# Bank assignment and PE/Activation issue order for the transposes, values and gates in `invert`

A Trainium2 kernel in raw Bass, reviewed for correctness before it was run.

## The reference

~~~python
import numpy as np
import jax
import jax.numpy as jnp
def _softmax(x, axis=-1):
    return jax.nn.softmax(x, axis=axis)
def _gelu(x):
    return jax.nn.gelu(x, approximate=True)
def _silu(x):
    return jax.nn.silu(x)
def _sigmoid(x):
    return jax.nn.sigmoid(x)
def _layernorm(x, axis=-1, eps=1e-05):
    m = jnp.mean(x, axis=axis, keepdims=True)
    v = jnp.var(x, axis=axis, keepdims=True)
    return (x - m) / jnp.sqrt(v + eps)
def _scatter_add(tgt, idx, src, axis=0):
    return tgt.at[idx].add(src)
def _segment_sum(src, seg, n):
    return jax.ops.segment_sum(src, seg, n)
kernel_name = 'mk_macaron_d1_jaxref_r4_a06285'
def setup_inputs(seed: int=0):
    np.random.seed(seed)
    _w = jnp.asarray
    def _L0_attn_setup():
        import jax, jax.numpy as jnp
        import numpy as np
        B, N, D, H = (2, 512, 256, 8)
        HD = D // H
        EPS = 1e-06
        def _interleave(a, b):
            return jnp.stack([a, b], axis=2).reshape(a.shape[0], 2 * a.shape[1], a.shape[2], a.shape[3])
        def _l2norm(x):
            return x / jnp.sqrt(jnp.sum(x * x, axis=-1, keepdims=True) + EPS)
        def _dense_rnn(x, Wq, Wk, Wv, Wf1, Wf2, Wbeta, Wog1, Wog2, norm_w, Wo):
            b, n, d = x.shape
            q = jax.nn.silu(x @ Wq)
            k = jax.nn.silu(x @ Wk)
            v = jax.nn.silu(x @ Wv)
            f = x @ Wf1 @ Wf2
            log_f = jax.nn.log_sigmoid(f)
            beta = jax.nn.sigmoid(x @ Wbeta) * 2.0
            shp = (b, n, H, HD)
            q, k, v, log_f = (t.reshape(shp) for t in (q, k, v, log_f))
            k = _l2norm(k)
            k_ = -beta[..., None] * k
            zero = jnp.zeros(shp, x.dtype)
            gk = _interleave(log_f, zero)
            a = _interleave(k_ * jnp.exp(log_f), k_)
            bb = _interleave(k, k)
            kk = _interleave(zero, k)
            vv = _interleave(zero, v)
            qq = _interleave(zero, q)
            seq = tuple((jnp.moveaxis(t, 1, 0) for t in (gk, a, bb, kk, vv, qq)))
            S0 = jnp.zeros((b, H, HD, HD), x.dtype)
            def step(S, inp):
                g, a_t, b_t, k_t, v_t, q_t = inp
                bS = jnp.einsum('bhk,bhkv->bhv', b_t, S)
                S = jnp.exp(g)[..., None] * S + a_t[..., None] * bS[:, :, None, :] + k_t[..., None] * v_t[:, :, None, :]
                o = jnp.einsum('bhk,bhkv->bhv', q_t, S)
                return (S, o)
            _, o = jax.lax.scan(step, S0, seq)
            o = jnp.moveaxis(o, 0, 1)[:, 1::2]
            out = o.reshape(b, n, d)
            gate = x @ Wog1 @ Wog2
            y = out * jax.nn.sigmoid(gate)
            yh = y.reshape(b, n, H, HD)
            yh = yh / jnp.sqrt(jnp.mean(yh * yh, axis=-1, keepdims=True) + EPS)
            y = yh.reshape(b, n, d) * norm_w
            return y @ Wo
        key = jax.random.key(seed)
        ks = jax.random.split(key, 11)
        std = 0.02
        w = lambda k, shape: jax.random.normal(k, shape, dtype=jnp.float32) * std
        return {'x': jax.random.normal(ks[0], (B, N, D), dtype=jnp.float32), 'Wq': w(ks[1], (D, D)), 'Wk': w(ks[2], (D, D)), 'Wv': w(ks[3], (D, D)), 'Wf1': w(ks[4], (D, HD)), 'Wf2': w(ks[5], (HD, D)), 'Wbeta': w(ks[6], (D, H)), 'Wog1': w(ks[7], (D, HD)), 'Wog2': w(ks[8], (HD, D)), 'norm_w': jnp.ones((D,), dtype=jnp.float32), 'Wo': w(ks[9], (D, D))}
    _L0_attn_in = _L0_attn_setup()
    def _L0_ffn_setup():
        import jax, jax.numpy as jnp
        import numpy as np
        TOPK = 2
        key = jax.random.key(seed)
        k0, k1, k2, k3 = jax.random.split(key, 4)
        B, S, H, I, E = (4, 512, 256, 512, 8)
        return {'hidden_states': jax.random.normal(k0, (B, S, H), dtype=jnp.float32), 'w1': jax.random.normal(k1, (E, 2 * I, H), dtype=jnp.float32) * 0.02, 'w2': jax.random.normal(k2, (E, H, I), dtype=jnp.float32) * 0.02, 'router_w': jax.random.normal(k3, (E, H), dtype=jnp.float32) * 0.02}
    _L0_ffn_in = _L0_ffn_setup()
    _d = {'L0_attn_x': _L0_attn_in['x'], 'L0_attn_Wq': _L0_attn_in['Wq'], 'L0_attn_Wk': _L0_attn_in['Wk'], 'L0_attn_Wv': _L0_attn_in['Wv'], 'L0_attn_Wf1': _L0_attn_in['Wf1'], 'L0_attn_Wf2': _L0_attn_in['Wf2'], 'L0_attn_Wbeta': _L0_attn_in['Wbeta'], 'L0_attn_Wog1': _L0_attn_in['Wog1'], 'L0_attn_Wog2': _L0_attn_in['Wog2'], 'L0_attn_norm_w': _L0_attn_in['norm_w'], 'L0_attn_Wo': _L0_attn_in['Wo'], 'L0_ffn_w1': _L0_ffn_in['w1'], 'L0_ffn_w2': _L0_ffn_in['w2'], 'L0_ffn_router_w': _L0_ffn_in['router_w']}
    _x0 = _d['L0_attn_x']
    _d['L0_attn_x'] = jax.random.normal(jax.random.fold_in(jax.random.key(seed), 1), (4, 1024, 256), dtype=_x0.dtype)
    del _x0
    return _d
def reference(L0_attn_x, L0_attn_Wq, L0_attn_Wk, L0_attn_Wv, L0_attn_Wf1, L0_attn_Wf2, L0_attn_Wbeta, L0_attn_Wog1, L0_attn_Wog2, L0_attn_norm_w, L0_attn_Wo, L0_ffn_w1, L0_ffn_w2, L0_ffn_router_w):
    def _L0_attn_ref(x, Wq, Wk, Wv, Wf1, Wf2, Wbeta, Wog1, Wog2, norm_w, Wo):
        import jax, jax.numpy as jnp
        import numpy as np
        B, N, D, H = (2, 512, 256, 8)
        HD = D // H
        EPS = 1e-06
        def _interleave(a, b):
            return jnp.stack([a, b], axis=2).reshape(a.shape[0], 2 * a.shape[1], a.shape[2], a.shape[3])
        def _l2norm(x):
            return x / jnp.sqrt(jnp.sum(x * x, axis=-1, keepdims=True) + EPS)
        def _dense_rnn(x, Wq, Wk, Wv, Wf1, Wf2, Wbeta, Wog1, Wog2, norm_w, Wo):
            b, n, d = x.shape
            q = jax.nn.silu(x @ Wq)
            k = jax.nn.silu(x @ Wk)
            v = jax.nn.silu(x @ Wv)
            f = x @ Wf1 @ Wf2
            log_f = jax.nn.log_sigmoid(f)
            beta = jax.nn.sigmoid(x @ Wbeta) * 2.0
            shp = (b, n, H, HD)
            q, k, v, log_f = (t.reshape(shp) for t in (q, k, v, log_f))
            k = _l2norm(k)
            k_ = -beta[..., None] * k
            zero = jnp.zeros(shp, x.dtype)
            gk = _interleave(log_f, zero)
            a = _interleave(k_ * jnp.exp(log_f), k_)
            bb = _interleave(k, k)
            kk = _interleave(zero, k)
            vv = _interleave(zero, v)
            qq = _interleave(zero, q)
            seq = tuple((jnp.moveaxis(t, 1, 0) for t in (gk, a, bb, kk, vv, qq)))
            S0 = jnp.zeros((b, H, HD, HD), x.dtype)
            def step(S, inp):
                g, a_t, b_t, k_t, v_t, q_t = inp
                bS = jnp.einsum('bhk,bhkv->bhv', b_t, S)
                S = jnp.exp(g)[..., None] * S + a_t[..., None] * bS[:, :, None, :] + k_t[..., None] * v_t[:, :, None, :]
                o = jnp.einsum('bhk,bhkv->bhv', q_t, S)
                return (S, o)
            _, o = jax.lax.scan(step, S0, seq)
            o = jnp.moveaxis(o, 0, 1)[:, 1::2]
            out = o.reshape(b, n, d)
            gate = x @ Wog1 @ Wog2
            y = out * jax.nn.sigmoid(gate)
            yh = y.reshape(b, n, H, HD)
            yh = yh / jnp.sqrt(jnp.mean(yh * yh, axis=-1, keepdims=True) + EPS)
            y = yh.reshape(b, n, d) * norm_w
            return y @ Wo
        return _dense_rnn(x, Wq, Wk, Wv, Wf1, Wf2, Wbeta, Wog1, Wog2, norm_w, Wo)
    def _L0_ffn_ref(hidden_states, w1, w2, router_w):
        import jax, jax.numpy as jnp
        import numpy as np
        TOPK = 2
        orig_shape = hidden_states.shape
        H = orig_shape[-1]
        E = w1.shape[0]
        I = w2.shape[-1]
        dtype = hidden_states.dtype
        x = hidden_states.reshape(-1, H)
        gating = x @ router_w.T
        probs = jax.nn.softmax(gating.astype(jnp.float32), axis=-1)
        topk_weights, selected_experts = jax.lax.top_k(probs, TOPK)
        topk_weights = topk_weights.astype(dtype)
        out = jnp.zeros_like(x)
        for e in range(E):
            ew = jnp.sum(topk_weights * (selected_experts == e), axis=-1, keepdims=True)
            h = x @ w1[e].T
            gate = jax.nn.silu(h[:, :I])
            y = h[:, I:] * gate @ w2[e].T
            out = out + y * ew
        return out.reshape(orig_shape)
    x = L0_attn_x
    x = x + 0.5 * _L0_ffn_ref(_layernorm(x, axis=-1), L0_ffn_w1, L0_ffn_w2, L0_ffn_router_w)
    x = x + _L0_attn_ref(_layernorm(x, axis=-1), L0_attn_Wq, L0_attn_Wk, L0_attn_Wv, L0_attn_Wf1, L0_attn_Wf2, L0_attn_Wbeta, L0_attn_Wog1, L0_attn_Wog2, L0_attn_norm_w, L0_attn_Wo)
    x = x + 0.5 * _L0_ffn_ref(_layernorm(x, axis=-1), L0_ffn_w1, L0_ffn_w2, L0_ffn_router_w)
    return x
_drawn_inputs = setup_inputs
def setup_inputs(seed=0):
    import zlib
    import numpy as np
    out = dict(_drawn_inputs(seed))
    spreads = {'L0_attn_norm_w': (1.0, 0.2)}
    factors = {'L0_attn_Wf1': 8.0,
     'L0_attn_Wf2': 8.0,
     'L0_attn_Wbeta': 23.453,
     'L0_attn_Wog1': 8.0,
     'L0_attn_Wog2': 8.0,
     'L0_ffn_w1': 8.0,
     'L0_ffn_w2': 8.0,
     'L0_ffn_router_w': 8.0}
    for name, (base, spread) in spreads.items():
        noise = np.random.default_rng([zlib.crc32(name.encode()), seed]).standard_normal(out[name].shape)
        drawn = base * np.exp(spread * noise) if base else spread * noise
        out[name] = jnp.asarray(drawn.astype(out[name].dtype))
    for name, factor in factors.items():
        out[name] = (out[name] * factor).astype(out[name].dtype)
    return out
~~~

## The kernel before

This version failed with a data race:

~~~text
PsumBankConflict: PSUM bank conflict (core 0): Activation READ(at_bank4) and the earlier PE WRITE(at_bank4) both use PSUM bank 4, partitions 0-31, and nothing orders them: the earlier instruction is PE instruction #2620 and engine Activation is only synchronized with PE instructions through #2598. Two engines may not access one 2048-byte PSUM bank within the same 32-partition quadrant at the same time, reads included and whether or not their bytes overlap (here partitions 0-127 on PE and 0-127 on Activation): the bank is one single-ported RAM per partition and the hardware does not arbitrate. On trn2 the NEFF runs to completion and NRT reports TRAINIUM_NC_ERROR_TYPE_PSUM_COLLISION (NRT_EXEC_COMPLETED_WITH_ERR, code 1004), a colliding read can return corrupted data and a colliding Activation or DVE write is mostly dropped; measured for every pairing of a PE write, an Activation read or write and a DVE read or write in one block, clean across quadrants and across banks. Order the two with a semaphore wait, or put them on different banks. (neuron-cc's scheduler fences such pairs, in a pass concourse does not run; Tile serializes the accesses to each PSUM bank.)
Prior Instruction I-5528 :  PE Matmult out=[dt.float32@at_bank4_set:[[512, 128], [1, 512]]] in=[dt.float32@at_gt_set+1024:[[2048, 128], [1, 512]], dt.float32@at_wv_set+256:[[512, 128], [1, 128]]] start_tensor_calc=False stop_tensor_calc=True tile_size=(128, 128) tile_position=(0, 0)  update:S[pass_val]++1
[cut]
~~~

Parts that the change does not touch are left out, as marked.

~~~python
import numpy as np
from contextlib import ExitStack
from dataclasses import dataclass
import concourse.bass as bass
from concourse import mybir
F32 = mybir.dt.float32
I32 = mybir.dt.int32
U32 = mybir.dt.uint32
ALU = mybir.AluOpType
ACT = mybir.ActivationFunctionType
AX = mybir.AxisListType
P = 128
BATCH, SEQ, DIM = 4, 1024, 256
TOKENS = BATCH * SEQ
KCH = DIM // P
EXPERTS, INNER, TOPK = 8, 512, 2
TILES = TOKENS // P
ICH = INNER // P
LN_EPS = 1e-5
SLOTS = TOKENS * TOPK // P + EXPERTS - 1
PAIRS = SLOTS // 2
assert SLOTS == 2 * PAIRS + 1
SPARE_TILES = EXPERTS - 1
AHEAD = 10
READY = 4
ROOM = TOKENS + P
XS_SPARE = EXPERTS * ROOM
XS_ROWS = XS_SPARE + SPARE_TILES * P
XW = DIM + 4
SUM_ROWS = TOKENS + P
GROUPS = 4
GT = TOKENS // P // GROUPS
LEAD, CHOSEN = 2, GROUPS - 1
HEADS, HD = 8, 32
HQ = P // HD
CHAINS = (HEADS // HQ) * BATCH
RANK = 32
EPS = 1e-6
CT = 16
SUB = 2 * CT
UN = 16
PT = CT * UN
PASSES = SEQ // PT
GS = CT + 1
LEVELS = (8, 4, 2, 1)
LW, RW = 16, 24
LOW, PAIR = 3, 2
FE = 12 * CT // 2
E_OFF = [0]
for _T in LEVELS[:LOW]:
    E_OFF.append(E_OFF[-1] + UN * (8 // _T) * (2 * _T + 1))
HS = 33 * SUB
FG = 2 * RANK + HEADS
# ... lines 54 to 91 left out
CONSTS = {"ident": P, "lower": P, "ones": P, "row": 64 + 2 * EXPERTS + TOKENS // P + SLOTS, "part": 1 + GT, "headsum": P, "headcol": HD}
SHARED = sum(w for n, w in CONSTS.items() if not n.startswith("head"))
# ... lines 94 to 116 left out
class Routing(Counting):
    def __init__(self, table, lasting, sb, sem, banks, rw, ident, rows, slot_u):
        super().__init__(lasting, sem("r_own"))
        self.rw, self.ident, self.lower = rw, ident, lasting["lower"]
# ... lines 121 to 191 left out
    def rank_vector(self, dve, g):
# ... lines 193 to 204 left out
        link(dve.tensor_reduce(r.rank[:, :, :], cube(r.beats), AX.X, ALU.add))
        dve.tensor_scalar(r.both[:, :, :], r.rank[:, :, :], float(TOPK), None, ALU.is_lt).then_inc(r.s_both, 1)
    def pick_vector(self, dve, g):
        r = self
# ... lines 209 to 252 left out
    def std_scalar(self, act, g):
        act.wait_ge(self.s_var, g + 1)
        act.activation(self.rstd[:, :], self.var[:, :], ACT.Ln).then_inc(self.s_ln, 1)
        act.wait_ge(self.s_ln, g + 1)
        act.activation(self.rstd[:, :], self.rstd[:, :], ACT.Exp, scale=-0.5).then_inc(self.s_std, 1)
    def turn_scalar(self, act, g, std=None, spare=None):
        r = self
# ... lines 260 to 273 left out
    def gate_tensor(self, pe, g, counts=None):
        r, b = self, g % len(self.rows)
        def gate(i):
            n = GT * g + i
            pe.wait_ge(r.s_xt, n + 1)
# ... lines 279 to 317 left out
    def count_tensor(self, pe, g):
# ... lines 319 to 322 left out
        flat = r.both[:, :, :].rearrange("p i e -> p (i e)")
        pe.matmul(r.p_c[g][0], r.lower[:, :], flat, start=True, stop=True).then_inc(r.s_cnt, 1)
        pe.matmul(r.p_c[g][1], r.ones[:, :], flat, start=True, stop=True).then_inc(r.s_cnt, 1)
def scatter(pool, rows, slot_u, xs, s_scat, tiles=range(GT)):
    for i in tiles:
        for c in range(TOPK):
            pool.indirect_dma_start(xs, bass.IndirectOffsetOnAxis(ap=slot_u[:, c, i:i + 1], axis=0), rows[:, i, :], None).then_inc(s_scat, 16)
class Table:
# ... lines 331 to 389 left out
    def rest_entries_vector(self, dve, r):
# ... lines 391 to 396 left out
        link(dve.tensor_scalar(rest, rest, t.used[0:1, 0:1], float(t.full), ALU.add, ALU.subtract))
        dve.tensor_copy(t.tile[:, t.full:SLOTS], rest).then_inc(t.s_tab, 1)
    def tail_rows(self, sp, e, empty, xs, s):
        if e == 0:
# ... lines 401 to 407 left out
def ffn_first(nc, tag, x_in, x1, a, xs, pool_sems):
    with ExitStack() as ctx:
        sems = []
        def sb(name, shape, dt=F32):
            return ctx.enter_context(nc.sbuf_tensor(f"{tag}_{name}", shape, dt))
        def sem(name):
            sems.append(ctx.enter_context(nc.semaphore(f"{tag}_{name}")))
            return sems[-1]
        psum = [ctx.enter_context(nc.psum_tensor(f"{tag}_bank{i}", [P, 512], F32)) for i in range(8)]
# ... lines 417 to 480 left out
        def first_gpsimd(pool):
            pool.wait_ge(s_cst, 16 * 2)
            table.empty(pool, empty, lasting["part"][:, 0:1])
            for g in range(LEAD):
                pool.wait_ge(r.s_rows, g + 1)
                scatter(pool, r.rows[g], r.slot_u[g], xs, pool_sems["scat"])
            pool.wait_ge(s_copy, 16 * BATCH * GROUPS)
        spent = [t[:, :, :].rearrange("p i d -> p (i d)") for t in x[0:LEAD]]
        ahead = [spent[m % LEAD][:, m // LEAD * XW:(m // LEAD + 1) * XW] for m in range(AHEAD)]
# ... lines 490 to 494 left out
def ffn_second(nc, tag, a, table, x2, out, xs, pool_sems):
    with ExitStack() as ctx:
        sems = []
        def sb(name, shape, dt=F32):
            return ctx.enter_context(nc.sbuf_tensor(f"{tag}_{name}", shape, dt))
        def sem(name):
            sems.append(ctx.enter_context(nc.semaphore(f"{tag}_{name}")))
            return sems[-1]
        psum = [ctx.enter_context(nc.psum_tensor(f"{tag}_bank{i}", [P, 512], F32)) for i in range(8)]
# ... lines 504 to 529 left out
        def copy_out(sp):
            for g in range(GROUPS):
                rows = slice(g * TOKENS // GROUPS, (g + 1) * TOKENS // GROUPS)
                sp.dma_start(out[rows, :].rearrange("(p i) d -> p (i d)", p=P),
                             x2[rows, :].rearrange("(p i) d -> p (i d)", p=P)).then_inc(s_copy, 16)
            sp.wait_ge(s_copy, 16 * GROUPS)
        wts = Weights(sb, sem)
        first = Front(first_sync, next_sync, None, first_scalar, first_tensor, first_gpsimd)
# ... lines 538 to 588 left out
def token_rows(t, first, count):
    return t[first:first + count * P, :].rearrange("(i p) d -> p i d", p=P)
def experts(nc, sb, sem, psum, a, ident, table, wts, xs, total, pool_sems, first_of, late, rows_ahead, finish=None):
    rows = [sb(f"tile{i}", [P, XW]) for i in range(2)]
    ahead = len(rows_ahead)
# ... lines 594 to 625 left out
    with nc.Block() as block:
        @block.sync
        def _(sp):
            def load(m, b):
# ... lines 630 to 632 left out
                t = sp.value_load(table.tile[0:1, bass.ds(m, 1)], min_val=0, max_val=XS_SPARE // P + SPARE_TILES - 1)
                sp.dma_start(tile(m, b), xs[bass.ds(t * P, P), :]).then_inc(s_ahead[m] if early(m, ahead - 2) else s_in[b], 16)
            first_of.sync(sp)
            sp.wait_ge(table.s_tab, 2)
# ... lines 637 to 659 left out
        def _(pe):
# ... lines 661 to 667 left out
            def up(m, b, half):
# ... lines 669 to 674 left out
                for i in range(ICH):
                    for k in range(KCH):
                        t = pe.matmul(bank[:, i * P:(i + 1) * P],
                                      half_now[half][b][:, k, i * P:(i + 1) * P],
                                      rowsT[b][:, k * P:(k + 1) * P], start=(k == 0), stop=(k == KCH - 1))
                t.then_inc(s_g if half == 0 else s_u, 1)
            def down(m, b, e):
                pe.wait_ge(s_act, m + 1)
# ... lines 683 to 725 left out
        def _(act):
# ... lines 727 to 737 left out
            def step(m, b, last=False):
# ... lines 739 to 745 left out
                if not early(m):
                    act.wait_ge(s_y, m - 1)
                act.activation(inner[b][:, :], p_g[b][:, :], ACT.Silu).then_inc(s_silu, 1)
                if not last:
                    fetch(act, act.copy, m + 1, 1 - b, 0)
# ... lines 751 to 839 left out
        def _(pool):
            def step(m, j, b):
                pool.wait_ge(s_ys, m + 1)
                if not (isinstance(m, int) and m == 0):
                    pool.wait_ge(s_out[1 - b], 16 * j if b == 0 else 16 * j + 16)
                pool.sem_inc(s_go, 1)
                pool.indirect_dma_start(total, bass.IndirectOffsetOnAxis(ap=place[b][:, 0:1], axis=0), yout[b][:, :], None,
# ... lines 847 to 883 left out
def attn(nc, x1, x2, xs, w, f_scr, table, pool_sems):
    cst = w
    with ExitStack() as ctx:
        def last(name, shape, dt=F32):
            return ctx.enter_context(nc.sbuf_tensor(f"at_{name}", shape, dt))
        kept = []
        psum = [ctx.enter_context(nc.psum_tensor(f"at_bank{i}", [P, 512], F32)) for i in range(2)]
        wide = ctx.enter_context(nc.psum_tensor("at_wide", [P, 1024], F32))
        psum += [wide[:, 0:512], wide[:, 512:1024]]
        psum += [ctx.enter_context(nc.psum_tensor(f"at_bank{i}", [P, 512], F32)) for i in range(4, 8)]
# ... lines 894 to 911 left out
        S = last("S", [P, CHAINS, HD])
        ta = last("ta", [P, UN, CHAINS, SUB + CT])
        for n in ("w", "const", "init", "stat", "in0", "in1"):
            kept.append(ctx.enter_context(nc.semaphore(f"at_{n}")))
        s_w, s_const, s_init, s_stat, *s_x = kept
        begin = ctx.enter_context(ExitStack())
        first_rows = {n: begin.enter_context(nc.sbuf_tensor(f"begin_{n}", [P, BATCH * PT // P, DIM], F32)) for n in ("xa", "ya")}
        first_rows["stats"] = begin.enter_context(nc.sbuf_tensor("begin_stats", [P, BATCH * PT // P, 6], F32))
# ... lines 920 to 928 left out
        def setup_scalar(act):
            act.dma_start(wrank[0:RANK, :], w["wf2"]).then_inc(s_w, 16)
            act.dma_start(wrank[RANK:2 * RANK, :], w["wog2"]).then_inc(s_w, 16)
            act.dma_start(wrank[2 * RANK:FG, :], cst["negsel"]).then_inc(s_w, 16)
            for h in range(2):
                act.wait_ge(s_x[h], 16 * BATCH // 2)
# ... lines 935 to 962 left out
        def emission(tag):
            scope, sems = ExitStack(), []
            def sb(name, shape, dt=F32, at=scope):
                return at.enter_context(nc.sbuf_tensor(f"{tag}_{name}", shape, dt))
            def sem(name):
                sems.append(scope.enter_context(nc.semaphore(f"{tag}_{name}")))
# ... lines 969 to 1000 left out
QUARTERS = [(g, c) for g in range(2) for c in range(2)]
BY_TIME = [(g, c) for c in range(2) for g in range(2)]
def both(t, g, c):
    return t[:, g * BATCH + 2 * c:g * BATCH + 2 * c + 2, :].rearrange("p c t -> p (c t)")
def between(nc, sb, sem, psum, prev, nxt, env, z, routing, setup=None):
# ... lines 1006 to 1010 left out
    NT = BATCH * PT // P
    JOBS = [(t, w, g, c) for t, w in ((k, wk), (q, wq)) for g, c in QUARTERS]
    SQUARES = [psum[i] for i in (3, 2, 0, 1)]
    def rows(t, n, b, first=0):
        return t[bass.ds(first + b * SEQ + n * PT, PT), :].rearrange("(i p) d -> p i d", p=P)
    with ExitStack() as scope:
# ... lines 1017 to 1032 left out
        with nc.Block() as block:
# ... lines 1034 to 1046 left out
            def _(pool):
                if ends:
                    for j, (g, c) in enumerate(BY_TIME):
                        pool.wait_ge(s_y, j + 1)
                        pool.tensor_tensor(sqy[j][:, :], both(o, g, c), both(o, g, c), ALU.mult).then_inc(s_sqy, 1)
                if begins:
                    for j, (g, c) in enumerate(QUARTERS):
                        pool.wait_ge(s_ev, j + 1)
                        pool.tensor_tensor(sqk[j][:, :], both(k, g, c), both(k, g, c), ALU.mult).then_inc(s_sq, 1)
            @block.tensor
            def _(pe):
                def job(j):
                    t, w, g, c = JOBS[j]
                    if j >= 3:
                        pe.wait_ge(s_ev, j - 2)
                    for kc in range(KCH):
                        i = pe.matmul(psum[j % 3][:, :], w[:, kc, g * P:(g + 1) * P], xT[:, kc, c * 512:(c + 1) * 512],
# ... lines 1064 to 1067 left out
                for first in (0, 2):
                    for j in range(first, first + 2) if ends else ():
                        pe.wait_ge(s_sqy, j + 1)
                        pe.matmul(psum[4 + j][:, :], headsum[:, :], sqy[j][:, :], start=True, stop=True).then_inc(s_ssy, 1)
                    for i in range(2 * first, 2 * first + 4) if begins else ():
                        pe.wait_ge(s_xn, i + 1)
# ... lines 1074 to 1097 left out
                if begins:
                    pe.wait_ge(s_fgc, 2)
                    for j, (g, c) in enumerate(QUARTERS):
                        if ends:
                            pe.wait_ge(s_ly, j + 1)
                        pe.matmul(psum[4 + j][:, :], wrank[0:RANK, g * P:(g + 1) * P], fg[0:RANK, c * 512:(c + 1) * 512],
                                  start=True, stop=True).then_inc(s_f, 1)
                if routes:
                    r.gate_tensor(pe, 0)
# ... lines 1107 to 1111 left out
                if begins:
                    for j in range(4, 8):
                        job(j)
                    for j in range(4):
                        pe.wait_ge(s_sq, j + 1)
                        pe.wait_ge(s_ev, min(j + 5, 8))
                        if j == 0 and ends:
                            pe.wait_ge(r.s_rows, 1)
                        pe.matmul(SQUARES[j][:, :], headsum[:, :], sqk[j][:, :], start=True, stop=True).then_inc(s_ss, 1)
                    pe.wait_ge(s_beta, 1)
                    for j, (g, c) in enumerate(QUARTERS):
                        pe.wait_ge(s_lf, j + 1)
                        pe.matmul(psum[4 + j][:, :], wrank[2 * RANK:FG, g * P:(g + 1) * P], fg[2 * RANK:FG, c * 512:(c + 1) * 512],
                                  start=True, stop=True).then_inc(s_bb, 1)
            @block.scalar
            def _(act):
                def job(j):
                    t, w, g, c = JOBS[j]
                    act.wait_ge(s_mm, j + 1)
                    act.activation(both(t, g, c), psum[j % 3][:, :], ACT.Silu).then_inc(s_ev, 1)
                def turn(i):
                    act.wait_ge(s_tr, i + 1)
                    act.copy(xT[:, :, i * P:(i + 1) * P], psum[i % 2][:, 0:DIM].rearrange("p (k t) -> p k t", k=KCH)).then_inc(s_xt, 1)
                act.preload_act_table_set("natural_log_exp_and_others")
                if setup is not None:
                    setup.scalar(act)
                if begins:
                    act.wait_ge(s_var, 1)
                    act.activation(rstd[:, :], var[:, :], ACT.Ln).then_inc(s_lv, 1)
                    act.wait_ge(s_lv, 1)
                    act.activation(rstd[:, :], rstd[:, :], ACT.Exp, scale=-0.5).then_inc(s_std, 1)
                def spread(j):
                    act.wait_ge(s_ssy, j + 1)
                    act.activation(ry[j][:, :], psum[4 + j][:, :], ACT.Ln, bias=eps4[:, 0:1], scale=1.0 / HD).then_inc(s_ly, 1)
                def inverse_root(j):
                    act.wait_ge(s_ly, j + 1)
                    act.activation(ry[j][:, :], ry[j][:, :], ACT.Exp, scale=-0.5).then_inc(s_ry, 1)
                def decayed(j):
                    act.wait_ge(s_a, j + 1)
                    act.activation(lg[j][:, :], lg[j][:, :], ACT.Exp, scale=-1.0).then_inc(s_e, 1)
                def log1p(j):
                    act.wait_ge(s_e, j + 1)
# ... lines 1154 to 1168 left out
                if begins:
                    for c in range(2):
                        act.wait_ge(s_fg, c + 1)
                        act.copy(fg[:, c * 512:(c + 1) * 512], psum[2 + c][0:FG, :]).then_inc(s_fgc, 1)
                    for j in range(4):
                        if routes and j == 2:
# ... lines 1175 to 1185 left out
                if begins:
# ... lines 1187 to 1189 left out
                    act.wait_ge(s_fgc, 2)
                    act.activation(fg[2 * RANK:FG, :], fg[2 * RANK:FG, :], ACT.Tanh, scale=0.5).then_inc(s_bt, 1)
                    for j in range(4, 8):
                        job(j)
                    act.preload_act_table_set("natural_log_exp_and_others")
                    for first in (0, 2):
# ... lines 1196 to 1199 left out
                        for j in two:
                            act.wait_ge(s_n1, j + 1)
                            act.activation(rn[j][:, :], rn[j][:, :], ACT.Exp, scale=-0.5).then_inc(s_n2, 1)
            @block.vector
            def _(dve):
# ... lines 1205 to 1228 left out
                for first in (0, 2):
                    if ends:
                        for g, c in BY_TIME[first:first + 2]:
                            dve.scalar_tensor_tensor(out=both(o, g, c), in0=both(gt, g, c), scalar=1.0, in1=both(o, g, c), op0=ALU.add, op1=ALU.mult).then_inc(s_y, 1)
                    if begins:
                        if first == 0:
# ... lines 1235 to 1239 left out
                if ends:
                    for j, (g, c) in enumerate(BY_TIME):
                        dve.wait_ge(s_ry, j + 1)
                        dve.tensor_tensor(both(o, g, c), both(o, g, c), ry[j][:, :], ALU.mult).then_inc(s_yn, 1)
                    for i in range(NT + 1):
                        if i < NT:
# ... lines 1246 to 1262 left out
                if begins:
                    dve.wait_ge(s_bt, 1)
                    dve.tensor_scalar(fg[2 * RANK:FG, :], fg[2 * RANK:FG, :], 1.0, None, ALU.add).then_inc(s_beta, 1)
                    for j, (g, c) in enumerate(QUARTERS):
                        dve.wait_ge(s_n2, j + 1)
                        dve.tensor_tensor(both(k, g, c), both(k, g, c), rn[j][:, :], ALU.mult).then_inc(s_kn, 1)
                        dve.wait_ge(s_kn, j + 1)
                        dve.wait_ge(s_bb, j + 1)
                        dve.tensor_tensor(both(kb, g, c), both(k, g, c), psum[4 + j][:, :], ALU.mult).then_inc(s_kb, 1)
def decays_and_triangles(nc, sb, sem, psum, s, env, last=False):
    (k, kf, kfk, q, kb, qb, lf, eg, ek, mask, headcol, f_scr) = (
        env[n] for n in "k kf kfk q kb qb lf eg ek mask headcol f_scr".split())
    HALVES = CHAINS // 2
    with ExitStack() as outer:
# ... lines 1277 to 1287 left out
        with ExitStack() as scope:
# ... lines 1289 to 1301 left out
            HG = UN // 2 * GS
            gx = [psum[i][:, 0:UN * GS].rearrange("p (u s) -> p u s", s=GS) for i in range(2)]
            pmask = [psum[i][:, UN * GS:UN * GS + HG] for i in range(2)]
            E = env["wide"]
# ... lines 1306 to 1311 left out
            def level(t, l):
                T = LEVELS[l]
# ... lines 1314 to 1316 left out
            def pairs(l, half):
                T = LEVELS[l]
                e = E[:, E_OFF[l] + half * T:E_OFF[l] + half * T + 1]
                return bass.AP(tensor=e.tensor, offset=e.offset, ap=[list(e.ap[0]), [(2 * T + 1) * (8 // T), UN], [2 * T + 1, 8 // T], [1, T], [1, 2]])
            def after(l):
                T = LEVELS[l]
# ... lines 1323 to 1329 left out
            with nc.Block() as block:
                @block.vector
                def _(dve):
# ... lines 1333 to 1355 left out
                    def keys(n):
# ... lines 1357 to 1360 left out
                        for l in (1, 2, 0):
                            T = LEVELS[l]
# ... lines 1363 to 1389 left out
                def _(pool):
                    def two(t, c):
                        return t[:, c, :].rearrange("p (n r) -> p n r", r=2)
                    for n in range(CHAINS):
# ... lines 1394 to 1399 left out
                        NB = PT // 2
# ... lines 1401 to 1420 left out
                def _(act):
# ... lines 1422 to 1437 left out
                    def exps(n):
# ... lines 1439 to 1442 left out
                        for l in (1, 2, 0):
                            T = LEVELS[l]
# ... lines 1445 to 1488 left out
                def _(pe):
                    def tiles(bank, u0, lo, hi):
                        for uu in range(UN // 2):
                            for h in range(HQ):
# ... lines 1493 to 1497 left out
                    def one(j, b):
# ... lines 1499 to 1501 left out
                        for x in range(4):
                            t = pe.matmul(p_f[x * HD:(x + 1) * HD, 0:UN // 4 * FE], headcol[:, :],
                                          prod[b][:, x * UN // 4 * FE:(x + 1) * UN // 4 * FE], start=True, stop=True)
                        t.then_inc(s_ts, 1)
                        pe.wait_ge(s_low, n + 1)
# ... lines 1507 to 1530 left out
    return t[bass.ds(first + b * SEQ + n * PT, PT), :].rearrange("(i p) d -> p i d", p=P)
def invert(nc, scope, sb, sem, psum, s, env, a_sb, a_top, tk, s_tk):
    ident, ta, mask, xT, fg, wv, wrank, v, gt = (env[n] for n in "ident ta mask xT fg wv wrank v gt".split())
    def tb(name, shape):
        return sb(name, shape, at=scope)
    ng, tm = tb("ng", [P, HQ * HS]), tb("tm", [P, HQ * HS])
    aq = tb("aq", [P, CT, HQ, SUB])
    zz, pr = tb("zz", [P, HQ * CT * CT]), tb("pr", [P, 3, HQ * CT * CT])
    s_zero, s_one, s_tp, s_ev, s_fine = sem("zero"), sem("one"), sem("tp"), sem("gev"), sem("fine")
    s_diag, s_aq, s_tc, s_bk, s_bke = sem("diag"), sem("aq"), sem("tc"), sem("bk"), sem("bke")
    s_inv, s_val, s_vale, s_acc = sem("inv"), sem("val"), sem("vale"), sem("acc")
    VALUES = [(t, g, c) for t in (v, gt) for g, c in QUARTERS]
    KEYS, GROUPS = 4 * LOW, 6 * LOW
    SIZES = (2, 4, 8, 16)
    SMALL = sum(2 * (2 * m - 1) for m in SIZES[:-1])
    TERMS = (0, 1, 2, 3, 5, 7, 9, 11, 15, 13)
    FORMED = (1, 2, 3, 7, 10, 13, 16, 19, 21, 22)
    PRODUCT, PARTS = FORMED[-1], len(TERMS)
    ring = [pr[:, i, :] for i in range(3)] + [zz[:, :]] + [
        a_top[:, :, :].rearrange("p g x -> p (g x)")[:, i * HQ * CT * CT:(i + 1) * HQ * CT * CT] for i in range(3)]
    def term(x):
        return ring[x % len(ring)].rearrange("p (b j i) -> p b j i", b=HQ, j=CT)
    z_sum = env["wide"][:, :].rearrange("p (b j i) -> p b j i", b=HQ, j=CT)
    x_sum = [psum[i][:, :].rearrange("p (b j i) -> p b j i", b=HQ, j=CT // 2) for i in range(2)]
    def back_bank(n):
        return psum[4 + n % 4]
    def square(t):
        return t[:, :].rearrange("p (h x) -> p h x", h=HQ)[:, :, 0:SUB * SUB].rearrange("p h (j i) -> p h j i", i=SUB)
    ngv, tmv = square(ng), square(tm)
    tc = a_sb[:, :, :].rearrange("p g c -> p (g c)")[:, 0:SUB * HQ * SUB].rearrange("p (j h i) -> p j h i", j=SUB, h=HQ)
    def place(n):
        return (LOW - 1 - n // 4, n % 4) if n < KEYS else (LOW - 1 - (n - KEYS) // 2, 4 + n % 2)
    def column(n, cc):
        level, x = place(n)[0], 4 * place(n)[1] + cc
        return a_sb[:, :, (level - 1) * RW + x] if level > 0 else a_top[:, :, x]
    def runs(n):
        level, gq = place(n)
        T = LEVELS[level]
        out = []
        per = 2 * T if gq < 4 else T
        base = 4 * (gq if gq < 4 else gq - 4)
        cc = 0
        while cc < 4:
            m, xx = (base + cc) // per, (base + cc) % per
            cnt = min(4 - cc, per - xx)
            row0 = 4 * T * m + 2 * T + xx if gq < 4 else 2 * T * m + T + xx
            out.append((cc, cnt, gq >= 4, row0, 4 * T * m, 2 * T * m, 2 * T))
            cc += cnt
        return out
    def sums(first, inner):
        return bass.AP(tensor=tk, offset=first, ap=[[HQ * FE, P]] + inner)
    def inverse(eng):
        n = [0]
        def step(ins):
            n[0] += 1
            ins.then_inc(s_inv, 1)
            if n[0] > 1:
                eng.wait_ge(s_inv, n[0] - 1)
        for size, m in enumerate(SIZES[:-1]):
            if size == 0:
                eng.wait_ge(s_fine, 1)
            else:
                eng.wait_ge(s_ev, 4 * size)
            blocks = HQ * SUB // (2 * m)
            def blk(t, j0, nj, i0, ni, dj=SUB, di=1):
# ... lines 1596 to 1618 left out
            def xmult(kk):
                rows = m - kk
                out = blk(tm, m, m, 0, m) if kk == 0 else pv[kk % 3][:, :, 0:rows, :]
                return eng.tensor_tensor(out, blk(tm, m + kk, rows, m + kk, m, di=0), z[:, :, kk:kk + 1, :].to_broadcast([P, blocks, rows, m]), ALU.mult)
            def xadd(kk):
# ... lines 1624 to 1642 left out
            return eng.tensor_tensor(a, a, b, ALU.add)
        for p, one, two in ((0, zterm, zpair), (1, xterm, xpair)):
            if p > 0:
                eng.wait_ge(s_acc, PARTS)
            for x in range(CT):
                if (p, x) == (0, 4):
                    eng.wait_ge(s_ev, GROUPS)
                if 7 <= x <= 10:
                    eng.wait_ge(s_acc, PARTS * p + x - 6)
                elif x in (12, 14):
                    eng.wait_ge(s_acc, PARTS * p + x // 2 - 1)
                step(one(x))
                if x in (5, 7, 9, 11, 13):
                    step(two(x - 2))
            step(two(CT - 3))
        assert n[0] == SMALL + 2 * PRODUCT
    with nc.Block() as block:
        @block.gpsimd
        def _(pool):
            pool.wait_ge(s_ev, GROUPS)
            scatter(pool, env["kept_rows"], env["kept_slots"], env["xs"], env["pool_sems"]["scat"])
            pool.wait_ge(env["pool_sems"]["scat"], (s + 1) * (16 * TOPK * GT))
        @block.tensor
        def _(pe):
            for n in range(GROUPS):
                if n >= 8:
                    pe.wait_ge(s_ev, n - 7)
                for cc in range(4):
                    t = pe.transpose(psum[n % 8][:, cc * P:(cc + 1) * P], column(n, cc), ident[:, :])
                t.then_inc(s_tp, 1)
            def back(n):
                if n < 4:
                    pe.wait_ge(s_vale, 5 + n)
                else:
                    pe.wait_ge(s_bke, n - 3)
                for cc in range(4):
                    src = aq[:, 4 * n + cc, :, :] if n < 4 else tc[:, 4 * (n - 4) + cc, :, :]
                    t = pe.transpose(back_bank(n)[:, cc * P:(cc + 1) * P], src.rearrange("p h i -> p (h i)"), ident[:, :])
                t.then_inc(s_bk, 1)
            def total(p, y):
                x = TERMS[y]
                pe.wait_ge(s_inv, SMALL + PRODUCT * p + FORMED[y])
                if p == 0:
                    for half in range(2):
                        heads = slice(half * HQ // 2, (half + 1) * HQ // 2)
                        t = pe.matmul(z_sum[:, heads, :, 0:CT - x], ident[:, :], term(x)[:, heads, :, 0:CT - x],
                                      start=(y == 0), stop=(y == PARTS - 1), skip_group_check=True)
                else:
                    H = CT // 2
                    if x < H:
                        pe.matmul(x_sum[0][:, :, x:H, :], ident[:, :], term(x)[:, :, 0:H - x, :],
                                  start=(y == 0), stop=(x == H - 1), skip_group_check=True)
                    first = max(x, H)
                    t = pe.matmul(x_sum[1][:, :, first - H:H, :], ident[:, :], term(x)[:, :, first - x:CT - x, :],
                                  start=(y == 0), stop=(y == PARTS - 1), skip_group_check=True)
                t.then_inc(s_acc, 1)
            for j, (t, g, c) in enumerate(VALUES):
                bank = psum[4 + j % 4]
                if j < 4:
                    pe.wait_ge(s_ev, 5 + j)
                    for kc in range(KCH):
                        t = pe.matmul(bank[:, :], wv[:, kc, g * P:(g + 1) * P], xT[:, kc, c * 512:(c + 1) * 512],
                                      start=(kc == 0), stop=(kc == KCH - 1))
                else:
                    pe.wait_ge(s_vale, j - 3)
                    t = pe.matmul(bank[:, :], wrank[RANK:2 * RANK, g * P:(g + 1) * P], fg[RANK:2 * RANK, c * 512:(c + 1) * 512], start=True, stop=True)
                t.then_inc(s_val, 1)
            pe.wait_ge(s_ev, GROUPS)
            pe.wait_ge(s_aq, 3)
            for y in range(PARTS):
                total(0, y)
                if 1 <= y <= 4:
                    back(y - 1)
                if y == 5:
                    pe.wait_ge(s_tc, 2)
                if 5 <= y <= 8:
                    back(y - 1)
            for y in range(PARTS):
                total(1, y)
            pe.wait_ge(s_tc, 3)
            back(8)
            back(9)
            pe.wait_ge(s_tc, 4)
            back(10)
            back(11)
        @block.scalar
        def _(act):
            def zeros(shape):
                return bass.AP(tensor=mask, offset=0, ap=[[UN * GS, P]] + [[0, n] for n in shape])
            def rest():
                for m in (1,) + SIZES:
                    blocks = HQ * SUB // (2 * m)
                    dst = bass.AP(tensor=tm, offset=m, ap=[[HQ * HS, P], [2 * m * (SUB + 1), blocks], [SUB, m], [1, m]])
                    act.copy(dst, zeros((blocks, m, m))).then_inc(s_zero, 1)
                act.copy(aq[:, :, :, :], zeros((CT, HQ, SUB))).then_inc(s_zero, 1)
                act.wait_ge(s_zero, len(SIZES) + 2)
                act.wait_ge(s_tk, 16 * CHAINS)
                for x in range(2):
                    dst = bass.AP(tensor=aq, offset=x, ap=[[HQ * CT * SUB, P], [SUB, HQ], [2 * (HQ * SUB + 2), CT // 2], [HQ * SUB + 2, 2]])
                    act.copy(dst, sums(2 + 2 * x, [[FE, HQ], [12, CT // 2], [1, 2]])).then_inc(s_aq, 1)
                dst = bass.AP(tensor=aq, offset=HQ * SUB, ap=[[HQ * CT * SUB, P], [SUB, HQ], [2 * HQ * SUB + 4, CT // 2], [1, 2]])
                act.copy(dst, sums(10, [[FE, HQ], [12, CT // 2], [1, 2]])).then_inc(s_aq, 1)
            for n in range(GROUPS):
                if n == KEYS:
                    rest()
                act.wait_ge(s_tp, n + 1)
                level = place(n)[0]
                bank = psum[n % 8][:, :].rearrange("p (c h l i) -> p h c l i", c=4, h=HQ, l=2)
                parts = [(slice(0, P), level - 1)] if level > 0 else [(slice(0, P // 2), 0), (slice(P // 2, P), 1)]
                for cc, cnt, isq, row0, i0, l0, width in runs(n):
                    for part, l in parts:
                        src = bank[part, :, cc:cc + cnt, l, l0:l0 + width]
                        dst = (aq[:, :, :, :].rearrange("p t h i -> p h t i") if isq else ngv)[part, :, row0:row0 + cnt, i0:i0 + width]
                        i = act.copy(dst, src)
                i.then_inc(s_ev, 1)
            def compact(rows, cols, src=None):
                src = tmv[:, :, rows, cols] if src is None else src
                act.copy(tc[:, rows, :, cols], src.rearrange("p h j i -> p j h i")).then_inc(s_tc, 1)
            def back(n):
                act.wait_ge(s_bk, n + 1)
                col = SUB + 4 * n if n < 4 else 4 * (n - 4)
                act.copy(ta[:, :, :, col:col + 4].rearrange("p u c j -> p c u j"),
                         back_bank(n)[:, :].rearrange("p (j c u) -> p c u j", j=4, c=CHAINS)).then_inc(s_bke, 1)
            act.preload_act_table_set("silu_and_others")
            for j, (t, g, c) in enumerate(VALUES):
                act.wait_ge(s_val, j + 1)
                if j < 4:
                    act.activation(both(t, g, c), psum[4 + j][:, :], ACT.Silu).then_inc(s_vale, 1)
                else:
                    act.activation(both(t, g, c), psum[j][:, :], ACT.Tanh, scale=0.5).then_inc(s_vale, 1)
            act.wait_ge(s_inv, SMALL)
            compact(slice(0, CT), slice(0, SUB))
            compact(slice(CT, SUB), slice(CT, SUB))
            for n in range(8):
                back(n)
            act.wait_ge(s_acc, PARTS + TERMS.index(CT // 2 - 1) + 1)
            compact(slice(CT, CT + CT // 2), slice(0, CT), x_sum[0])
            act.wait_ge(s_acc, 2 * PARTS)
            compact(slice(CT + CT // 2, SUB), slice(0, CT), x_sum[1])
            for n in range(8, 12):
                back(n)
        @block.vector
        def _(dve):
            dve.memset(tm[:, :].rearrange("p (h j s) -> p h j s", h=HQ, s=SUB + 1)[:, :, :, 0:1], 1.0).then_inc(s_one, 1)
            dve.wait_ge(s_tk, 16 * CHAINS)
            dst = bass.AP(tensor=tm, offset=SUB, ap=[[HQ * HS, P], [4 * (SUB + 1), HQ * CT // 2], [2 * (SUB + 1), 2]])
            dve.tensor_copy(dst, sums(0, [[12, HQ * CT // 2], [1, 2]])).then_inc(s_diag, 1)
            dst = bass.AP(tensor=ng, offset=2 * SUB, ap=[[HQ * HS, P], [4 * (SUB + 1), HQ * CT // 2], [SUB, 2], [1, 2]])
            dve.tensor_copy(dst, sums(6, [[12, HQ * CT // 2], [2, 2], [1, 2]])).then_inc(s_fine, 1)
            dve.wait_ge(s_one, 1)
            dve.wait_ge(s_diag, 1)
            inverse(dve)
def scan(nc, sb, sem, psum, s, env, z, nxt):
    k, q, kb, v, eg, ek, ta, S = (env[n] for n in "k q kb v eg ek ta S".split())
    o, xa, stats, s_pre, s_nxt = (z[n] for n in ("o", "xa", "stats", "pre", "nxt"))
    NT = BATCH * PT // P
    HC = CHAINS // 2
    KQ = SUB + CT
    RO = KQ + SUB
    with ExitStack() as scope:
# ... lines 1803 to 1818 left out
        STAT = 6
        with nc.Block() as block:
# ... lines 1821 to 1855 left out
            def _(pe):
                def step(u, b):
# ... lines 1858 to 1862 left out
                    for f in range(2):
# ... lines 1864 to 1869 left out
                        tiles(lambda c, r: pe.matmul(b_p[f][r, c, 0:KQ], S[r, ch + c, :], kq[b][r, ch + c, :],
                                                     start=(c == 0), stop=False, skip_group_check=True)).then_inc(s_r[f], 1)
                    for f in range(2):
                        ch = HC * f
# ... lines 1874 to 1877 left out
                        tiles(lambda c, r: pe.matmul(b_u[f][r, c * HD:(c + 1) * HD], tu[b][r, ch + c, :], R[f][r, c, :],
                                                     start=True, stop=True)).then_inc(s_u[f], 1)
                    for f in range(2):
                        ch = HC * f
# ... lines 1882 to 1885 left out
                        tiles(lambda c, r: pe.matmul(b_p[f][r, c, SUB:RO], U[f][r, c, :], ar[b][r, ch + c, :],
                                                     start=False, stop=(c == HC - 1), skip_group_check=True)).then_inc(s_d[f], 1)
                with pe.Fori(0, UN // 2) as j:
                    for b in range(2):
# ... lines 1890 to 1967 left out
def pool_dma_semaphores(nc, ctx, tag):
    return {n: ctx.enter_context(nc.semaphore(f"{tag}_{n}")) for n in ("scat", "late", "out0", "out1")}
def macaron(nc, a, x, out):
    def scratch(name, shape):
        return nc.dram_tensor(name, shape, F32, kind="Internal").ap()
    with ExitStack() as ctx:
# ... lines 1974 to 1977 left out
        def sb(name, shape, dt=F32):
            return ctx.enter_context(nc.sbuf_tensor(f"table_{name}", shape, dt))
        table = Table(sb, lambda n: ctx.enter_context(nc.semaphore(f"table_{n}")), CHOSEN)
# ... lines 1981 to 1996 left out
def kernel(**inputs):
# ... lines 1998 to 2001 left out
    for name, a in layouts({k: np.asarray(v) for k, v in inputs.items()}).items():
        a = np.ascontiguousarray(a)
        arrays[f"in_{name}_dram"] = a
        aps[name] = nc.dram_tensor(f"in_{name}_dram", a.shape, mybir.dt.from_np(a.dtype), kind="ExternalInput").ap()
    out = nc.dram_tensor("out_0_dram", (TOKENS, DIM), F32, kind="ExternalOutput").ap()
# ... lines 2007 to 2010 left out
~~~

## The change

The change puts the value projections between the key transposes and the query transposes, so that PE has work while Activation clears and fills `aq`. Query groups now turn over in PSUM banks 0 to 3 only, through `forth_bank`, which leaves banks 4 to 7 to the values, then the gates, then the transposes back. Activation follows the same order: key spreads, `rest`, values, query spreads, gates. The waits are restated to match the new previous user of each bank.

~~~diff
--- before.py
+++ after.py
@@ -1551,8 +1551,10 @@
     def term(x):
         return ring[x % len(ring)].rearrange("p (b j i) -> p b j i", b=HQ, j=CT)
     z_sum = env["wide"][:, :].rearrange("p (b j i) -> p b j i", b=HQ, j=CT)
     x_sum = [psum[i][:, :].rearrange("p (b j i) -> p b j i", b=HQ, j=CT // 2) for i in range(2)]
+    def forth_bank(n):
+        return psum[n % 8] if n < KEYS else psum[n % 4]
     def back_bank(n):
         return psum[4 + n % 4]
     def square(t):
         return t[:, :].rearrange("p (h x) -> p h x", h=HQ)[:, :, 0:SUB * SUB].rearrange("p h (j i) -> p h j i", i=SUB)
@@ -1663,13 +1665,15 @@
             scatter(pool, env["kept_rows"], env["kept_slots"], env["xs"], env["pool_sems"]["scat"])
             pool.wait_ge(env["pool_sems"]["scat"], (s + 1) * (16 * TOPK * GT))
         @block.tensor
         def _(pe):
-            for n in range(GROUPS):
-                if n >= 8:
+            def forth(n):
+                if n >= KEYS:
+                    pe.wait_ge(s_ev, n - 3)
+                elif n >= 8:
                     pe.wait_ge(s_ev, n - 7)
                 for cc in range(4):
-                    t = pe.transpose(psum[n % 8][:, cc * P:(cc + 1) * P], column(n, cc), ident[:, :])
+                    t = pe.transpose(forth_bank(n)[:, cc * P:(cc + 1) * P], column(n, cc), ident[:, :])
                 t.then_inc(s_tp, 1)
             def back(n):
                 if n < 4:
                     pe.wait_ge(s_vale, 5 + n)
@@ -1695,19 +1699,28 @@
                     first = max(x, H)
                     t = pe.matmul(x_sum[1][:, :, first - H:H, :], ident[:, :], term(x)[:, :, first - x:CT - x, :],
                                   start=(y == 0), stop=(y == PARTS - 1), skip_group_check=True)
                 t.then_inc(s_acc, 1)
-            for j, (t, g, c) in enumerate(VALUES):
-                bank = psum[4 + j % 4]
-                if j < 4:
-                    pe.wait_ge(s_ev, 5 + j)
-                    for kc in range(KCH):
-                        t = pe.matmul(bank[:, :], wv[:, kc, g * P:(g + 1) * P], xT[:, kc, c * 512:(c + 1) * 512],
-                                      start=(kc == 0), stop=(kc == KCH - 1))
-                else:
-                    pe.wait_ge(s_vale, j - 3)
-                    t = pe.matmul(bank[:, :], wrank[RANK:2 * RANK, g * P:(g + 1) * P], fg[RANK:2 * RANK, c * 512:(c + 1) * 512], start=True, stop=True)
+            def value(j):
+                t, g, c = VALUES[j]
+                pe.wait_ge(s_ev, 5 + j)
+                for kc in range(KCH):
+                    t = pe.matmul(psum[4 + j][:, :], wv[:, kc, g * P:(g + 1) * P], xT[:, kc, c * 512:(c + 1) * 512],
+                                  start=(kc == 0), stop=(kc == KCH - 1))
                 t.then_inc(s_val, 1)
+            def gate(j):
+                t, g, c = VALUES[j]
+                pe.wait_ge(s_vale, j - 3)
+                pe.matmul(psum[j][:, :], wrank[RANK:2 * RANK, g * P:(g + 1) * P], fg[RANK:2 * RANK, c * 512:(c + 1) * 512],
+                          start=True, stop=True).then_inc(s_val, 1)
+            for n in range(KEYS):
+                forth(n)
+            for j in range(4):
+                value(j)
+            for n in range(KEYS, GROUPS):
+                forth(n)
+            for j in range(4, 8):
+                gate(j)
             pe.wait_ge(s_ev, GROUPS)
             pe.wait_ge(s_aq, 3)
             for y in range(PARTS):
                 total(0, y)
@@ -1741,14 +1754,12 @@
                     dst = bass.AP(tensor=aq, offset=x, ap=[[HQ * CT * SUB, P], [SUB, HQ], [2 * (HQ * SUB + 2), CT // 2], [HQ * SUB + 2, 2]])
                     act.copy(dst, sums(2 + 2 * x, [[FE, HQ], [12, CT // 2], [1, 2]])).then_inc(s_aq, 1)
                 dst = bass.AP(tensor=aq, offset=HQ * SUB, ap=[[HQ * CT * SUB, P], [SUB, HQ], [2 * HQ * SUB + 4, CT // 2], [1, 2]])
                 act.copy(dst, sums(10, [[FE, HQ], [12, CT // 2], [1, 2]])).then_inc(s_aq, 1)
-            for n in range(GROUPS):
-                if n == KEYS:
-                    rest()
+            def spread(n):
                 act.wait_ge(s_tp, n + 1)
                 level = place(n)[0]
-                bank = psum[n % 8][:, :].rearrange("p (c h l i) -> p h c l i", c=4, h=HQ, l=2)
+                bank = forth_bank(n)[:, :].rearrange("p (c h l i) -> p h c l i", c=4, h=HQ, l=2)
                 parts = [(slice(0, P), level - 1)] if level > 0 else [(slice(0, P // 2), 0), (slice(P // 2, P), 1)]
                 for cc, cnt, isq, row0, i0, l0, width in runs(n):
                     for part, l in parts:
                         src = bank[part, :, cc:cc + cnt, l, l0:l0 + width]
@@ -1762,15 +1773,26 @@
                 act.wait_ge(s_bk, n + 1)
                 col = SUB + 4 * n if n < 4 else 4 * (n - 4)
                 act.copy(ta[:, :, :, col:col + 4].rearrange("p u c j -> p c u j"),
                          back_bank(n)[:, :].rearrange("p (j c u) -> p c u j", j=4, c=CHAINS)).then_inc(s_bke, 1)
+            def value(j):
+                t, g, c = VALUES[j]
+                act.wait_ge(s_val, j + 1)
+                act.activation(both(t, g, c), psum[4 + j][:, :], ACT.Silu).then_inc(s_vale, 1)
+            def gate(j):
+                t, g, c = VALUES[j]
+                act.wait_ge(s_val, j + 1)
+                act.activation(both(t, g, c), psum[j][:, :], ACT.Tanh, scale=0.5).then_inc(s_vale, 1)
+            for n in range(KEYS):
+                spread(n)
             act.preload_act_table_set("silu_and_others")
-            for j, (t, g, c) in enumerate(VALUES):
-                act.wait_ge(s_val, j + 1)
-                if j < 4:
-                    act.activation(both(t, g, c), psum[4 + j][:, :], ACT.Silu).then_inc(s_vale, 1)
-                else:
-                    act.activation(both(t, g, c), psum[j][:, :], ACT.Tanh, scale=0.5).then_inc(s_vale, 1)
+            rest()
+            for j in range(4):
+                value(j)
+            for n in range(KEYS, GROUPS):
+                spread(n)
+            for j in range(4, 8):
+                gate(j)
             act.wait_ge(s_inv, SMALL)
             compact(slice(0, CT), slice(0, SUB))
             compact(slice(CT, SUB), slice(CT, SUB))
             for n in range(8):
~~~

## The check

The check is the build for the chip, then a run in the instruction-level simulator with its race detector on. The run must end, and the outputs must be finite and agree with the reference within bounds. The ways it can end:

A. it passes
B. a data race: two accesses to the same memory (SBUF, PSUM or DRAM) that nothing orders, a PSUM bank conflict among them
C. a semaphore race: a wait that different increments can meet, or an increment or clear that is not ordered with a wait and can change what the wait sees
D. deadlock or hang: instructions wait on each other for ever, whether the build finds the cycle, the simulator stops, or the run times out
E. NaN or inf turns up in an output or on the way
F. wrong values: finite, but they differ from the reference by more than the check allows
G. a read of memory that was never written or still holds another tile's data, or an access out of bounds
H. the build refuses the kernel: no space, an operand or instruction that the hardware rules do not allow, or a check of the builder such as low-precision accumulation
I. the chip stops the program with an error

## The review, before the run

The constants are `KEYS` = 12, `GROUPS` = 18, `PARTS` = 10 and `SMALL` = 50. There are eight `VALUES`: 0–3 go to `v` and 4–7 to `gt`.

**The old fault.** Group 12 was in bank 4 (12 % 8). `value(0)` overwrote bank 4 after `s_ev >= 5`, which only proves that group 4 was read. Under the Trainium skill's PSUM page, two engines may not touch one bank and quadrant at once, so every bank handover needs an order.

**Banks 0–3.**
- Groups 0–3 need no wait.
- Groups 8–11 wait for `n - 7`, which is 1 to 4, so `spread(n - 8)` has read the bank.
- Groups 12–15 use `psum[n % 4]` and wait for `n - 3`, which is 9 to 12, so `spread(8..11)` has finished.
- Groups 16 and 17 wait for 13 and 14, so `spread(12)` and `spread(13)` have finished.
- `spread(n)` reads the same `forth_bank(n)` after `s_tp >= n + 1`.
- `total` writes `wide` (banks 2 and 3) and `x_sum` (banks 0 and 1) only after `s_ev >= 18`.

**Banks 4–7.**
- Only groups 4–7 of the forward transposes use these banks now.
- `value(j)` waits for `5 + j`, which means `spread(4 + j)` is done. That is now the last forward reader of the bank.
- `gate(j)` waits for `s_vale >= j - 3`, so the Silu of value `j - 4` has read bank `j`.
- `back(n)` for n < 4 waits for `s_vale >= 5 + n`, so `gate(4 + n)` has been read.
- Later backs wait for `s_bke >= n - 3`, the previous back in that bank.

**Counts.**
- `s_tp` and `s_ev` reach 18 in ascending group order on both engines.
- `s_val` and `s_vale` reach 8: `value` increments once, on the last `kc`, and `gate` increments once.
- `rest` raises `s_zero` 5 + 1 = 6 times and waits for `len(SIZES) + 2` = 6. `s_aq` reaches 3.
- Each of these semaphores has one incrementing engine in the block, so no wait can be met by a different source.

**Deadlock.**
- PE runs `forth` 0–11, `value` 0–3, `forth` 12–17, `gate` 4–7. Activation runs `spread` 0–11, `rest`, `value` 0–3, `spread` 12–17, `gate` 4–7.
- `forth(12..15)` needs only the key spreads. `forth(16)` needs `spread(12)`, which needs only `forth(12)` and the values already issued.
- `rest` waits on its own `s_zero` and on `s_tk`, which does not come from this PE stream.
- The vector engine's wait for `GROUPS` before ring slot 4 depends on no gate. No cycle closes.

**SBUF hazards from the reordering.**
- The error text shows the value matmul reading its moving operand from `at_gt`, so `xT` shares storage with `gt`. `gate(4)` on Activation waits for `s_val >= 5`, after all four values on PE, so no gate overwrites a live `xT`.
- `v` can now be written before the query transposes have read `a_sb` and `a_top`. `v` must survive until `scan`, while `tc` and `ring` overwrite parts of those two, so sharing is unlikely. The allocation itself is not shown.
- `tc` is written after `spread(17)`, so every PE read of `a_sb` has ended. Slots in `a_top` are written after `s_ev >= 18`.
- Query spreads into `aq` come after `rest` has zeroed it and waited.

**Tables and builder.** The copies in `rest` now follow the `silu_and_others` preload. The Trainium skill's ScalarE page says copy appears in every set, and `compact` already copied under this set. The nested functions bind their locals properly, and `value` increments on its last matmul.

**Numerics.** Operands and accumulation flags are unchanged, and each `start`/`stop` pair has its own bank. `total` starts at x = 0, which covers the full output.

**Least trust.** The place is the handover from key groups to query groups in banks 0–3, which the numbers above close. Next is `between` for later passes, where old `gt` is read while new `xT` is written. The failed run was cut short by its error, so it may not have reached that code. `BY_TIME` consumes column half 0 of `gt` before the row tiles 0–3 that overwrite it, and `s_xn` then `s_tr` carry that order to Activation, although some of those lines are hidden.

Chances: A 86%, B 5%, C 1%, D 2%, E 1%, F 3%, G 1%, H 1%, I 0%.

Forecast: A.

## The result

The version failed with a data race.

~~~text
RaceCondition: Single-core race (core 0)
READ(pass_ng) without proper synchronization with prior op WRITE(pass_ng) which is Activation instruction #425, but this READ is only synchronized with Activation instructions through #424.
Prior Instruction I-5686 : ACT TensorCopy wait:S[pass_tp]>=9 out=[dt.float32@pass_ng_set+512:[[4224, 64], [1056, 4], [32, 4], [1, 16]]] in=[dt.float32@at_bank0_set:[[512, 64], [32, 4], [128, 4], [1, 16]]] 
Current Instruction I-5894 : DVE TensorTensor wait:S[pass_inv]>=50 out=[dt.float32@pass_pr_set:[[3072, 128], [1, 1024]]] in=[dt.float32@pass_ng_set+527:[[4224, 128], [1056, 4], [32, 16], [0, 16]], dt.float32@pass_tm_set+480:[[4224, 128], [1056, 4], [0, 16], [1, 16]]] op=AluOpType.mult  update:S[pass_inv]++1
~~~

## The repair

A later version passed the same check. Against the failing version:

~~~diff
--- before.py
+++ after.py
@@ -1637,18 +1637,19 @@
         def xterm(x):
             rows = CT - x
             return eng.tensor_tensor(term(x)[:, :, 0:rows, :], blk(tm, CT + x, rows, CT + x, CT, di=0), z_sum[:, :, x:x + 1, :].to_broadcast([P, HQ, rows, CT]), ALU.mult)
         def zpair(x):
             a, b = term(x)[:, :, :, 0:CT - 1 - x], term(x + 1)[:, :, :, 0:CT - 1 - x]
             return eng.tensor_tensor(a, a, b, ALU.add)
         def xpair(x):
             a, b = term(x)[:, :, 1:CT - x, :], term(x + 1)[:, :, 0:CT - 1 - x, :]
             return eng.tensor_tensor(a, a, b, ALU.add)
+        eng.wait_ge(s_ev, KEYS)
         for p, one, two in ((0, zterm, zpair), (1, xterm, xpair)):
             if p > 0:
                 eng.wait_ge(s_acc, PARTS)
             for x in range(CT):
                 if (p, x) == (0, 4):
                     eng.wait_ge(s_ev, GROUPS)
                 if 7 <= x <= 10:
                     eng.wait_ge(s_acc, PARTS * p + x - 6)
                 elif x in (12, 14):
~~~

## Why

The race is on `ng`, between an Activation write and a vector-engine read. It is not on a PSUM bank.

**The write.** The prior instruction waits for `S[pass_tp]>=9`, and `spread(n)` waits for `n + 1`, so it belongs to `spread(8)`. `place(8)` gives level 0 and quarter 0. `runs(8)` then has T = 8, `row0` = 16, four rows and width 16. In `ngv` a row is 32 elements, so the write starts at 16 × 32 = 512, as printed: rows 16–19, columns 0–15. Level 0 is split into two partition halves, so `spread(8)` makes two copies. The reported one covers 64 partitions and carries no increment. Only the second copy raises `s_ev` to 9.

**The read.** The offset 527 is 16 × 32 + 15, and the pattern takes 16 rows at step 32. The instruction reads column 15 of rows 16–31 in each head, multiplies by row 15 of `tm` (480 = 15 × 32), and fills a whole 1024-element slot at the start of `pr`. Its wait value, 50, is `SMALL`. This is the first z term of the final combine, x = 0. It needs the rows written by `spread(8)` to `spread(11)`.

**The waits.** `inverse` waits `eng.wait_ge(s_ev, 4 * size)`. `SIZES[:-1]` has three entries, so `size` stops at 2 and the largest value is 8. That proves `spread(7)` done, which fits "through #424" when the next copy, #425, is the first of `spread(8)`. The next printed wait on `s_ev` is `eng.wait_ge(s_ev, GROUPS)`, guarded by `if (p, x) == (0, 4):`. The terms x = 0 to 3 come before it. The `s_acc` waits start at x = 7, and the vector engine's own waits on `s_inv` order it against its own steps, not against Activation. Nothing printed orders terms 0–3 after `spread(8)` to `spread(11)`.

**The repair.** `eng.wait_ge(s_ev, KEYS)` before the `p` loop is the whole repair. Activation raises `s_ev` in group order, so 12 proves all key spreads are finished, both halves of each level-0 group included. This is a real ordering and not a way to quiet the detector. It cannot stall, because `spread(0)` to `spread(11)` come first in Activation's stream and their transposes first on PE, and none of the printed waits among them depends on `inverse`. The later wait for `GROUPS` stays. It protects the ring slots in `a_top`, which query transposes still read, and has nothing to do with this race. The repaired version keeps `forth_bank`, the new issue order and the new PE waits, and it passed, so those are not at fault.

**Not settled.** The change does not touch `inverse`, and the earlier version also issued spreads in group order, so on the printed lines the gap is older than the change. The earlier run stopped at the bank-4 conflict, so whether it held this race too is not run. The bodies of the z terms are left out; the x = 0 reading rests on the tool's operands.

## On a chip

It could do harm on a chip: the Trainium skill's architecture page says that engines run in parallel, are ordered only by semaphores, and that unsynchronised access to the same memory is a real hazard. If Activation fell behind, the first z terms would multiply unwritten or older `ng` values and the result would be wrong with no error. The code puts 30 vector steps of the m = 8 level between the wait for 8 and the first z term, so Activation may often finish in time, but no run on a chip is shown.

## The review in hindsight

The review checked the vector engine's waits for deadlock and for the ring slots in `a_top`, and not for what that engine reads: "The vector engine's wait for `GROUPS` before ring slot 4 depends on no gate. No cycle closes." It did not ask whether this wait and the earlier ones cover the data that the first z terms read. Its SBUF section was limited to "hazards from the reordering" and named `xT`, `gt`, `v`, `a_sb`, `a_top`, `tc`, `ring` and `aq`. It never listed `ng`, although `spread` writes `ngv` for every key group.

The printed lines raised the question. `4 * size` reaches 4 and 8, while the key groups number `KEYS` = 12. The next wait on `s_ev` comes only at x = 4 of the combine, after four terms have been issued. A table of `s_ev` values on the vector engine would have shown no wait for 9 to 12 before the x = 0 term. Which rows that term reads was in lines left out, so the review could not prove the overlap, but it could have named `ng` as the unclosed place.

The bank and count work agrees with the repaired version, which kept those lines and passed. The place of least trust was put first on the handover in banks 0–3 and next on `between`, and B was given 5%.

## What to carry to other kernels

When a failed run stopped at its first error, the code after that error has not been cleared, so review the waits the change does not touch as well. For each counting semaphore, list the values each consumer waits for against the buffers each increment completes. A loop that stops one level early can leave the last level's data without a wait. A later wait placed for another buffer protects only the instructions after it.
